# A change to a kernel

A Trainium2 kernel in raw Bass. Each change is traced through the code before it is run; then its result is given, and at the end why.

## The inputs

From the reference program:

~~~python
kernel_name = 'mk_prb_d2_jaxref_r8_a6a3e3'
~~~

The reference program's inputs, by name, type and shape:

~~~text
L0_attn_u: float32 [4, 256, 512]
L0_attn_Lambda_ri: float32 [64, 2]
L0_attn_p_ri: float32 [64, 2]
L0_attn_q_ri: float32 [64, 2]
L0_attn_Vc_ri: float32 [64, 64, 2]
L0_attn_Ct_ri: float32 [1, 64, 2]
L0_attn_Bp: float32 [64, 1]
L0_attn_D: float32 [1]
L0_attn_log_step: float32 [1]
L0_ffn_W_gate: float32 [1376, 512]
L0_ffn_W_up: float32 [1376, 512]
L0_ffn_W_down: float32 [512, 1376]
L1_attn_wq: float32 [512, 6144]
L1_attn_wkv: float32 [512, 8256]
L1_attn_wo: float32 [4096, 512]
L1_ffn_W_base: float32 [512, 512]
L1_ffn_b_base: float32 [512]
L1_ffn_W_gate: float32 [8, 512]
L1_ffn_W_thr: float32 [512]
L1_ffn_b_thr: float32 [1]
L1_ffn_A_w: float32 [8, 16, 512]
L1_ffn_B_w: float32 [8, 512, 16]
~~~

## The kernel

This version passes the check below. Parts that the changes do not touch are left out, as marked.

~~~python
from contextlib import ExitStack
import concourse.bass as bass
from concourse import mybir
P = 128
F32 = mybir.dt.float32
F32R = mybir.dt.float32r
ALU = mybir.AluOpType
ACT = mybir.ActivationFunctionType
AX_X = mybir.AxisListType.X
BATCH, SEQ, DM = 4, 256, 512
TOK = BATCH * SEQ
NT = TOK // P
KD = DM // P
HALF = TOK // 2
TH = NT // 2
# ... lines 16 to 23 left out
NE, RANK = 8, 16
ER = NE * RANK
WC = DM + ER + NE + 2
CUT = 384
# ... lines 28 to 35 left out
         ("S", 4), ("T", 3), ("V", 6), ("V", 7), ("K", 1, 1), ("O", 3)]
for _p, _unit in enumerate([("Q", 2, 0), ("K", 2, 0), ("Q", 2, 1), ("K", 2, 1),
                            ("Q", 3, 0), ("K", 3, 0), ("Q", 3, 1), ("K", 3, 1)], 5):
    START += [("S", _p), ("T", _p - 1), _unit, ("O", _p - 1)]
GROUP = START + [
    ("S", 13), ("T", 12), ("Q", 4, 0), ("O", 12),
    ("S", 14), ("T", 13), ("K", 4, 0), ("O", 13),
    ("S", 15), ("T", 14), ("V", 8), ("O", 14), ("W", 0), ("T", 15), ("V", 9), ("O", 15)] + [("W", t) for t in range(NT)][1:]
LAST_GROUP = START + [
    ("S", 13), ("T", 12), ("A", 0), ("O", 12),
    ("S", 14), ("T", 13), ("A", 1), ("A", 2), ("O", 13),
    ("S", 15), ("T", 14), ("A", 3), ("O", 14), ("A", 4), ("T", 15), ("A", 5), ("O", 15), ("A", 6), ("A", 7)] + [
    ("B", t) for t in range(NT)]
def units(steps):
# ... lines 50 to 56 stand in the diff
          ("N", 14), ("N", 15)]
LAST_SPLITS = [s for s in SPLITS if s[0] != "v" and s not in (("q", 4), ("k", 4))]
NQK = 2 * GH
NVO = GH + KD
RING = 2
def matmul3(nc, out, w_hi, w_lo, x_hi, x_lo, first, last):
    nc.tensor.matmul(out, w_hi, x_hi, start=first, stop=False)
    nc.tensor.matmul(out, w_hi, x_lo, start=False, stop=False)
    return nc.tensor.matmul(out, w_lo, x_hi, start=False, stop=last)
def as_f32(ap):
    return ap.bitcast(F32)
def layer0(nc, sem, shared, ins, ffn_sb, expert_sb, small_sb):
    acc, xT_hi, xT_lo, ident, ident_dram, banks, y_done = shared
    (x, w_gu, w_down, lam, p_ri, q_ri, ct, vc, bp, d_skip, log_step, om_rows, om_cols, tables,
# ... lines 71 to 78 stand in the diff
    wc_stage = tab[:, 0:KD * WC].rearrange("p (k n) -> p k n", k=KD)
# ... lines 80 to 85 stand in the diff
    gw = s4[:, 4, 0:TH * NE].rearrange("p (t e) -> p t e", t=TH)
    x_loaded = [sem(f"x_loaded{t}") for t in range(NT)]
    ident_loaded = sem("ident_loaded")
    gu_loaded = [sem(f"gu_loaded{i}") for i in range(2)]
    wd_loaded = [sem(f"wd_loaded{i}") for i in range(2)]
    s4_loaded = sem("s4_loaded")
    tab_loaded = sem("tab_loaded")
    wc_loaded = sem("wc_loaded")
    bias_loaded = sem("bias_loaded")
    gu_hi_done = sem("gu_hi_done")
    gu_ready = sem("gu_ready")
    gu_used = sem("gu_used")
    wait_passed = sem("wait_passed")
    silu_done = sem("silu_done")
# ... lines 100 to 112 left out
    zeros_set = sem("zeros_set")
# ... lines 114 to 120 left out
    toep_ready = sem("toep_ready")
    x1_done = sem("x1_done")
    comb_hi_done = sem("comb_hi_done")
    comb_ready = sem("comb_ready")
    base_done = sem("base_done")
    hg_done = sem("hg_done")
    base_added = sem("base_added")
    bias_added = sem("bias_added")
    ge_in = sem("ge_in")
    ge_done = sem("ge_done")
    hw_done = sem("hw_done")
    hwT_done = sem("hwT_done")
    hwT_hi_done = sem("hwT_hi_done")
    hwT_lo_done = sem("hwT_lo_done")
# ... lines 135 to 140 stand in the diff
                for j in range(2):
                    n = half * NF + j
                    body(it * 2 + j, n % 2, it + n // 2)
        if end > NF // 2:
            n = half * NF + NF - 1
            body(NF - 1, n % 2, n // 2)
    def sync_program(sp):
        def load_x(t):
            sp.dma_start(acc[:, t, :], x[t * P:(t + 1) * P, :]).then_inc(x_loaded[t], 16)
        def load_gu(f, i, seen):
            sp.wait_ge(gu_ready, seen * 2 + i + 1)
            sp.dma_start(gu_stage[:, i], w_gu[f]).then_inc(gu_loaded[i], 16)
        for t in range(TH):
            load_x(t)
        sp.dma_start(ident[:, :], ident_dram).then_inc(ident_loaded, 16)
# ... lines 156 to 170 left out
        for half in range(2):
# ... lines 172 to 182 left out
        sp.wait_ge(comb_ready, KD + 1)
        sp.wait_ge(xT_done, 2 * NT)
    def gpsimd_program(pool):
        for half in range(2):
            def split_gu(f, i, seen):
                n = seen * 2 + i
                pool.wait_ge(gu_loaded[i], seen * 16 + 16)
                pool.wait_ge(gu_used, n + 1)
                pool.sem_inc(wait_passed, 1)
                nc.gpsimd.tensor_scalar(gu_hi[:, i], gu_stage[:, i], 1.0, 1.0, ALU.mult, ALU.mult).then_inc(gu_hi_done, 1)
                pool.wait_ge(gu_hi_done, n + 1)
                nc.gpsimd.tensor_tensor(gu_lo[:, i], gu_stage[:, i], as_f32(gu_hi[:, i]),
                                        ALU.subtract).then_inc(gu_ready, 1)
            if half:
                ffn_tiles(pool, half, split_gu, 0, 2)
                pool.wait_ge(wc_loaded, 32)
                for k in range(KD):
                    nc.gpsimd.tensor_scalar(wc_hi[:, k], wc_stage[:, k], 1.0, 1.0,
                                            ALU.mult, ALU.mult).then_inc(comb_hi_done, 1)
                    pool.wait_ge(comb_hi_done, k + 1)
                    nc.gpsimd.tensor_tensor(wc_lo[:, k], wc_stage[:, k], as_f32(wc_hi[:, k]),
                                            ALU.subtract).then_inc(comb_ready, 1)
# ... lines 205 to 207 left out
            for c in range(NF):
# ... lines 209 to 215 left out
                nc.gpsimd.tensor_tensor(wd_lo[:, i], wd_stage[:, i], as_f32(wd_hi[:, i]),
                                        ALU.subtract).then_inc(wd_ready, 1)
                if n == 9:
                    pool.wait_ge(toep_copied, 1)
                    nc.gpsimd.affine_select(out=s4[:, 5, 0:P], in_=s4[:, 5, 0:P], compare_op=ALU.is_ge, fill=0.0,
                                            base=0, pattern=[[1, P]], channel_multiplier=-1).then_inc(toep_masked, 1)
        nc.gpsimd.tensor_scalar(wb_hi[:, :], wb_stage, 1.0, 1.0, ALU.mult, ALU.mult).then_inc(comb_hi_done, 1)
        pool.wait_ge(comb_hi_done, KD + 1)
        nc.gpsimd.tensor_tensor(wb_lo[:, :], wb_stage, as_f32(wb_hi[:, :]), ALU.subtract).then_inc(comb_ready, 1)
        pool.wait_ge(bias_loaded, 32)
        for t in range(NT):
            pool.wait_ge(xn_done, NT + t + 1)
            nc.gpsimd.tensor_tensor(acc[:, t, :], acc[:, t, :], bias, ALU.add).then_inc(bias_added, 1)
    def scalar_program(act, ahead):
# ... lines 230 to 234 left out
        def xT_evac(n, bank):
            act.wait_ge(xT_done, n + 1)
            t = n % NT
            nc.scalar.activation(xT_hi[:, :, t * P:(t + 1) * P],
                                 banks[:, bank, :].rearrange("p (k n) -> p k n", k=KD),
                                 ACT.Copy).then_inc(xT_hi_done, 1)
        def ffn(half):
            def silu_tile(f, i, seen):
                n = seen * 2 + i
                act.wait_ge(gu_used, n + 3)
                nc.scalar.activation(work[:, i], banks[:, G + 2 * i], ACT.Silu).then_inc(silu_done, 1)
                act.wait_ge(h_done, n + 3)
                nc.scalar.activation(hT_hi[:, f], work[:, 2 + i], ACT.Copy).then_inc(h_hi_done, 1)
            ffn_tiles(act, half, silu_tile)
        def hg_copy(tiles):
            for n in tiles:
                half, t = n // TH, n % TH
# ... lines 252 to 270 stand in the diff
            xT_evac(t, D + t)
        ffn(0)
        sqrt_var(2)
        for t in range(TH, NT):
            xT_evac(t, G + t - TH)
        act.wait_ge(toep_ready, 1)
        nc.scalar.activation(toep_hi[:, P:], s4[:, 6, :], ACT.Copy).then_inc(toep_ready, 1)
        ffn(1)
        sqrt_var(3)
        for t in range(TH):
            xT_evac(NT + t, G + t)
        sqrt_var(4)
        hg_copy(range(0, 2))
        for t in range(TH, NT):
            xT_evac(NT + t, D + t - TH)
# ... lines 286 to 296 stand in the diff
            chained[0] += 1
            ins.then_inc(dve_chain, 1)
            dve.wait_ge(dve_chain, chained[0])
        nc.vector.memset(gt[:, 8, :], 1.0).then_inc(ones_set, 1)
        dve.sem_inc(h_done, 2)
        dve.sem_inc(gu_ready, 2)
        dve.sem_inc(gu_used, 2)
        nc.vector.memset(as_f32(toep_lo[:, 0:P]), 0.0).then_inc(zeros_set, 1)
        nc.vector.memset(as_f32(toep_hi[:, 0:P]), 0.0)
        def stats(t):
            return nc.vector.bn_stats(st[:, t % TH, :], acc[:, t, :])
        def variance(tiles):
            for t in tiles:
# ... lines 310 to 312 left out
            nc.vector.tensor_scalar(ln[:, 0, js], mv[:, js, 1], EPS, None, ALU.add).then_inc(var_done, 1)
        def inverse_deviation(n, tiles):
# ... lines 315 to 319 left out
            link(nc.vector.tensor_scalar(y, y, -0.5, 1.5, ALU.mult, ALU.add))
            link(nc.vector.tensor_tensor(inv, inv, y, ALU.mult))
        def normalise(tiles):
            for t in tiles:
                j = t % TH
                nc.vector.tensor_scalar(work[:, j], acc[:, t, :], mv[:, j, 0:1], ln[:, 2, j:j + 1],
                                        ALU.subtract, ALU.mult).then_inc(xn_done, 1)
        def norm(n, tiles):
            variance(tiles)
            inverse_deviation(n, tiles)
            normalise(tiles)
# ... lines 331 to 335 left out
        def xT_evac(n, bank):
            dve.wait_ge(xT_hi_done, n + 1)
            cols = slice((n % NT) * P, (n % NT + 1) * P)
            nc.vector.tensor_tensor(xT_lo[:, :, cols], banks[:, bank, :].rearrange("p (k n) -> p k n", k=KD),
                                    as_f32(xT_hi[:, :, cols]), ALU.subtract).then_inc(xT_lo_done, 1)
        def ffn(half, between):
            def h_tile(f, i, seen):
                n = seen * 2 + i
                dve.wait_ge(silu_done, n + 1)
                nc.vector.tensor_tensor(work[:, 2 + i], banks[:, G + 2 * i + 1], work[:, i],
                                        ALU.mult).then_inc(h_done, 1)
                dve.wait_ge(h_hi_done, n + 1)
                nc.vector.tensor_tensor(hT_lo[:, f], work[:, 2 + i], as_f32(hT_hi[:, f]),
                                        ALU.subtract).then_inc(h_lo_done, 1)
            cuts = [0, *sorted(between), NF // 2 + 1]
            for first, end in zip(cuts, cuts[1:]):
                if first in between:
                    between[first]()
                ffn_tiles(dve, half, h_tile, first, end)
        one_m, one_p, w_im, dr, di, sq = (s4[0:NS, i, :] for i in range(6))
        def step_size():
# ... lines 357 to 359 left out
            link(nc.vector.tensor_scalar(n, xx, 1.4426950408889634, 1.5 * 2 ** 23, ALU.mult, ALU.add))
            link(nc.vector.tensor_scalar(n, n, -1.5 * 2 ** 23, None, ALU.add))
            link(nc.vector.scalar_tensor_tensor(r, n, -0.693359375, xx, ALU.mult, ALU.add))
            link(nc.vector.scalar_tensor_tensor(r, n, 2.12194440e-4, r, ALU.mult, ALU.add))
            nc.vector.tensor_scalar(exi[:, :], n, 127.0, 2.0 ** 23, ALU.add, ALU.mult)
            link(nc.vector.tensor_scalar(poly, r, 1 / 5040, 1 / 720, ALU.mult, ALU.add))
            for coef in (1 / 120, 1 / 24, 1 / 6, 1 / 2, 1.0, 1.0):
                link(nc.vector.tensor_scalar(poly, poly, r, coef, ALU.mult, ALU.add))
            link(nc.vector.tensor_scalar(sm[:, 9:10], poly, as_f32(exi[:, :]), 2.0, ALU.mult, ALU.mult))
        def cauchy_d():
            link(nc.vector.tensor_scalar(sm[:, 11:12], sm[:, 0:1], -1.0, None, ALU.mult))
            nc.vector.tensor_scalar(bb[:, 4:5], sm[:, 1:2], -1.0, None, ALU.mult)
            link(nc.vector.tensor_tensor(sm[:, 10:11], sm[:, 11:12], sm[:, 9:10], ALU.subtract))
            link(nc.vector.tensor_scalar(dr, one_m, sm[:, 9:10], None, ALU.mult))
            link(nc.vector.scalar_tensor_tensor(dr, one_p, sm[:, 11:12], dr, ALU.mult, ALU.add))
            link(nc.vector.scalar_tensor_tensor(dr, w_im, sm[:, 1:2], dr, ALU.mult, ALU.add))
            link(nc.vector.tensor_scalar(di, w_im, sm[:, 10:11], None, ALU.mult))
            link(nc.vector.scalar_tensor_tensor(di, one_p, bb[:, 4:5], di, ALU.mult, ALU.add))
        def cauchy_inverse():
            link(nc.vector.tensor_tensor(sq, dr, dr, ALU.mult))
            link(nc.vector.tensor_tensor(one_m, di, di, ALU.mult))
            link(nc.vector.tensor_tensor(sq, sq, one_m, ALU.add))
# ... lines 382 to 384 left out
        def cauchy_numerators():
            for c in range(2):
                link(nc.vector.tensor_tensor(sq[:, 0:NS], vcs[:, c * NS:(c + 1) * NS], bps[:, :], ALU.mult))
                link(nc.vector.tensor_reduce(bb[:, 2 * c:2 * c + 1], sq[:, 0:NS], AX_X, ALU.add))
            nc.vector.tensor_copy(bb[:, 1:2], sm[:, 2:3])
            link(nc.vector.tensor_copy(bb[:, 3:4], sm[:, 3:4]))
            for n, a in enumerate((6, 4)):
                re, im = sm[:, a:a + 1], sm[:, a + 1:a + 2]
                link(nc.vector.tensor_scalar(bb[:, 5:7], bb[:, 0:2], re, None, ALU.mult))
                link(nc.vector.scalar_tensor_tensor(vv[:, 2 * n:2 * n + 2], bb[:, 2:4], im, bb[:, 5:7],
                                                    ALU.mult, ALU.add))
                link(nc.vector.tensor_scalar(bb[:, 5:7], bb[:, 0:2], im, None, ALU.mult))
                link(nc.vector.scalar_tensor_tensor(vv[:, 4 + 2 * n:6 + 2 * n], bb[:, 2:4], re, bb[:, 5:7],
                                                    ALU.mult, ALU.subtract))
# ... lines 399 to 401 left out
        def roots():
            dve.wait_ge(cauchy_done, 1)
            nc.vector.tensor_copy(A[:, :, :], banks[:, D, 0:KD * 8].rearrange("p (t c) -> p t c",
# ... lines 405 to 411 left out
            def cmul(o, u, v, t):
# ... lines 413 to 416 left out
                nc.vector.tensor_tensor(c(o), c(t), c(t + 1), ALU.subtract)
                link(nc.vector.tensor_tensor(c(o + 1), c(t + 2), c(t + 3), ALU.add))
                return c(o), c(o + 1)
            den = cmul(0, (wr, wi), a(3), 8)
            link(nc.vector.tensor_scalar(c(0), c(0), 1.0, None, ALU.add))
# ... lines 422 to 425 left out
            link(nc.vector.tensor_tensor(c(8), c(8), c(9), ALU.add))
# ... lines 427 to 430 left out
            nc.vector.tensor_tensor(c(8), a(0)[0], quo[0], ALU.subtract)
            link(nc.vector.tensor_tensor(c(9), a(0)[1], quo[1], ALU.subtract))
            link(nc.vector.tensor_scalar(cs[:, 8:10, :], cs[:, 8:10, :], 2.0 / DM, None, ALU.mult))
        def phases():
            dve.wait_ge(tab_loaded, 16)
            for t in range(KD):
                re, im = cs[:, 8, t:t + 1], cs[:, 9, t:t + 1]
                nc.vector.tensor_scalar(s4[:, 6, 0:P], cos_t[:, t, 0:P], re, None, ALU.mult)
                link(nc.vector.tensor_scalar(s4[:, 6, P:2 * P], cos_t[:, t, 0:P], im, None, ALU.mult))
                nc.vector.scalar_tensor_tensor(uv[:, 0, t], sin_t[:, t, 0:P], im, s4[:, 6, 0:P], ALU.mult, ALU.add)
                link(nc.vector.scalar_tensor_tensor(uv[:, 1, t], sin_t[:, t, 0:P], re, s4[:, 6, P:2 * P],
                                                    ALU.mult, ALU.subtract))
            dve.sem_inc(uv_done, 1)
        def toeplitz():
            dve.wait_ge(toep_done, 1)
            nc.vector.tensor_copy(s4[:, 5, :], banks[:, G + 1, :]).then_inc(toep_copied, 1)
            dve.wait_ge(toep_masked, 1)
            nc.vector.tensor_copy(s4[:, 6, P:], s4[:, 5, P:])
            nc.vector.scalar_tensor_tensor(s4[:, 6, 0:P], ident[:, :], dsk[:, 0:1], s4[:, 5, 0:P],
                                           ALU.mult, ALU.add).then_inc(toep_ready, 1)
            dve.wait_ge(toep_ready, 2)
            nc.vector.tensor_tensor(toep_lo[:, P:], s4[:, 6, :], as_f32(toep_hi[:, P:]),
                                    ALU.subtract).then_inc(toep_ready, 1)
        def residual(half):
            for t in range(half * TH, half * TH + TH + half):
                if t < half * TH + TH:
                    dve.wait_ge(y_done, t + 1)
                    nc.vector.tensor_tensor(acc[:, t, :], acc[:, t, :], banks[:, D + t % TH, :],
                                            ALU.add).then_inc(x1_done, 1)
                if half and t > TH:
                    dve.wait_ge(x1_done, t)
                    ins = stats(t - 1)
            if half:
                link(ins)
# ... lines 465 to 471 stand in the diff
            nc.vector.tensor_tensor(acc[:, t, CUT:DM], acc[:, t, CUT:DM], banks[:, bank + 1, 0:DM - CUT],
                                    ALU.add).then_inc(base_added, 1)
        def gates(half):
            dve.wait_ge(hg_done, half * TH + TH)
            logits = hg[:, :, ER:ER + NE]
            def wide(i):
                return gt[:, i, :].unsqueeze(2).broadcast_to([P, TH, NE])
            link(nc.vector.tensor_reduce(gt[:, 2, :], logits, AX_X, ALU.max))
            nc.vector.tensor_tensor(ge, logits, wide(2), ALU.subtract).then_inc(ge_in, 1)
            nc.vector.tensor_scalar(gt[:, 0, :], hg[:, :, ER + NE], dsk[:, 1:2], None, ALU.add).then_inc(ge_in, 1)
            dve.wait_ge(ge_done, 2 * half + 2)
            nc.vector.tensor_reduce(gt[:, 3, :], ge, AX_X, ALU.add)
            link(nc.vector.tensor_scalar(gt[:, 4, :], gt[:, 1, :], 1.0, None, ALU.add))
            nc.vector.reciprocal(gt[:, 5, :], gt[:, 3, :])
            link(nc.vector.reciprocal(gt[:, 6, :], gt[:, 4, :]))
            nc.vector.tensor_tensor(gw, ge, wide(5), ALU.mult)
            link(nc.vector.tensor_scalar(gt[:, 6, :], gt[:, 6, :], MAX_THRESHOLD, None, ALU.mult))
            link(nc.vector.tensor_tensor(gw, gw, wide(6), ALU.subtract))
            link(nc.vector.tensor_scalar(gw, gw, 0.0, None, ALU.max))
            link(nc.vector.tensor_reduce(gt[:, 7, :], gw, AX_X, ALU.add))
            link(nc.vector.tensor_scalar(gt[:, 8, :], gt[:, 7, :], 0.0, None, ALU.is_equal))
            link(nc.vector.tensor_tensor(gt[:, 7, :], gt[:, 7, :], gt[:, 8, :], ALU.add))
            link(nc.vector.reciprocal(gt[:, 9, :], gt[:, 7, :]))
# ... lines 495 to 519 stand in the diff
        load_stats(second)
        inverse_deviation(0, first)
# ... lines 522 to 531 stand in the diff
        load_stats(range(TH, NT))
        norm(2, range(TH, NT))
        for t in range(TH, NT):
            xT_evac(t, G + t - TH)
        toeplitz()
        residual(0)
        ffn(1, {})
        for t in range(TH):
            ins = stats(t)
        link(ins)
        norm(3, range(TH))
        for t in range(TH):
            xT_evac(NT + t, G + t)
        residual(1)
        norm(4, range(TH, NT))
        for n in range(2):
            linear_add(n)
        for t in range(TH, NT):
            xT_evac(NT + t, D + t - TH)
        for n in range(2, TH):
            linear_add(n)
# ... lines 553 to 563 stand in the diff
            for k in range(KD):
                ins = nc.tensor.transpose(banks[:, bank, k * P:(k + 1) * P],
                                          work[:, n % TH, k * P:(k + 1) * P], ident[:, :])
            ins.then_inc(xT_done, 1)
        def gate_up(half):
            def tile(f, i, seen):
                n = seen * 2 + i
                pe.wait_ge(gu_ready, n + 3)
                pe.wait_ge(h_done, n + 1)
                for m in range(2):
                    for k in range(KD):
                        cols = slice(half * HALF, (half + 1) * HALF)
                        ins = matmul3(nc, banks[:, G + 2 * i + m], gu_hi[:, i, m, k], gu_lo[:, i, m, k],
                                      xT_hi[:, k, cols], xT_lo[:, k, cols], k == 0, k == KD - 1)
                ins.then_inc(gu_used, 1)
            return tile
        def down(half, chunks):
            for c in chunks:
# ... lines 582 to 584 left out
                for t in range(TH):
                    cols = slice(t * P, (t + 1) * P)
                    ins = matmul3(nc, banks[:, D + t], hT_hi[:, c, cols], hT_lo[:, c, cols],
                                  wd_hi[:, n % 2], wd_lo[:, n % 2], c == 0, False)
                ins.then_inc(wd_used, 1)
        def convolve(half):
            pe.wait_ge(toep_ready, 3)
            for t in range(half * TH, half * TH + TH):
                cols = slice(t * P, (t + 1) * P)
                for j in range(KD):
                    lo = min(j * P, DM - 2 * P)
                    src = slice(P + lo - j * P, P + DM - j * P)
                    ins = matmul3(nc, banks[:, D + t % TH, lo:DM], xT_hi[:, j, cols], xT_lo[:, j, cols],
                                  toep_hi[:, src], toep_lo[:, src], False, j == KD - 1)
# ... lines 599 to 647 stand in the diff
        for t in range(KD):
            out = banks[:, D, 8 * t:8 * t + 8]
            nc.tensor.matmul(out, s4[0:NS, 3, t * P:(t + 1) * P], vv[:, 0:8], start=True, stop=False)
            ins = nc.tensor.matmul(out, s4[0:NS, 4, t * P:(t + 1) * P], vv[:, 8:16], start=False, stop=True)
        ins.then_inc(cauchy_done, 1)
        ffn_tiles(pe, 0, gate_up(0), 5, 6)
        pe.wait_ge(cauchy_read, 1)
        down(0, range(0, 6))
        for t in range(TH, NT):
            transposes(t, G + t - TH)
        down(0, range(6, 8))
        pe.wait_ge(xT_lo_done, NT)
        pe.wait_ge(uv_done, 1)
        for i, table in enumerate((cos_t, sin_t)):
            for t in range(KD):
                ins = nc.tensor.matmul(banks[:, G + 1, :], uv[:, i, t], table[:, t, :],
                                       start=i + t == 0, stop=i * KD + t == 2 * KD - 1)
        ins.then_inc(toep_done, 1)
        down(0, range(8, NF))
        convolve(0)
        ffn_tiles(pe, 1, gate_up(1), 0, 6)
        pe.wait_ge(x1_done, TH)
        down(1, range(0, 6))
        for t in range(TH):
            transposes(NT + t, G + t)
        down(1, range(6, NF))
        convolve(1)
        for n in range(2):
            linear(n)
        pe.wait_ge(x1_done, NT)
        for t in range(TH, NT):
# ... lines 679 to 690 stand in the diff
    w_qk, w_v, w_o, mask_dram, out = ins
    oT_hi, oT_lo, wo_hi, wo_lo = late_sb
    (qT_hi, qT_lo, kT_hi, kT_lo, v_hi, v_lo, q_full, k_full, v_full, p_full, wqk_stage, wvo_stage, wqk_hi, wqk_lo,
     wv_hi, wv_lo, prob, pT_hi, pT_lo, mask, top, total, inv) = attention_sb
    G, S, T, O = 0, 4, 6, 7
    mask_loaded = sem("mask_loaded")
    qk_loaded = [sem(f"qk_loaded{i}") for i in range(RING)]
    vo_loaded = [sem(f"vo_loaded{i}") for i in range(RING)]
    qk_ready = sem("qk_ready")
    vo_ready = sem("vo_ready")
    unit_free = sem("unit_free")
    oT_ready = sem("oT_ready")
    QK0, VO0, FREE0, OT0 = 2 * RING, RING, GBANKS, 1
# ... lines 704 to 730 left out
    def unit_bank(n):
        return banks[:, G + (n - 1) % GBANKS]
# ... lines 733 to 736 left out
    def unit_parts(step, bank):
        if step[0] == "V":
            b = step[1] // 2 % BATCH
            return (bank, v_hi[:, b], v_lo[:, b]), None
        two = slice(2 * step[2], 2 * step[2] + 2)
        tiles = bank.rearrange("p (b r n) -> p b r n", b=2, r=2)
        if step[0] == "Q":
            return (tiles[:, :, 1], qT_hi[:, two], qT_lo[:, two]), (tiles[:, :, 0], q_full[:, two])
        cols = slice(step[2] * HALF, (step[2] + 1) * HALF)
        return (bank, kT_hi[:, cols], kT_lo[:, cols]), (tiles[:, :, 0], k_full[:, two])
# ... lines 747 to 749 left out
    def sync_program(sp):
# ... lines 751 to 767 left out
        for t in range(NT):
            sp.wait_ge(unit_free, (NG - 1) * NU + unit(LAST_GROUP, ("B", t)) + FREE0)
            sp.dma_start(out[t * P:(t + 1) * P, :], acc[:, t, :]).then_inc(out_done, 16)
        sp.wait_ge(out_done, 16 * NT)
    def gpsimd_program(pool):
        def split(src, hi, lo, count, ready):
            nc.gpsimd.tensor_scalar(hi, src, 1.0, 1.0, ALU.mult, ALU.mult).then_inc(split_hi, 1)
            pool.wait_ge(split_hi, count)
            nc.gpsimd.tensor_tensor(lo, src, as_f32(hi), ALU.subtract).then_inc(ready, 1)
        pool.wait_ge(qk_loaded[0], 16)
        for m in range(2):
            split(wqk_stage[:, 0, m], wqk_hi[:, 0, m], wqk_lo[:, 0, m], m + 1, qk_ready)
        for k in range(KD):
            pool.wait_ge(vo_loaded[k % RING], 16 * (k // RING + 1))
            split(wvo_stage[:, k % RING], wv_hi[:, k], wv_lo[:, k], 2 + k + 1, vo_ready)
        def group(g, splits):
            pieces = 2 + KD
            for kind, n in splits:
# ... lines 786 to 805 left out
                split(src, hi, lo, g * (NQK + NVO) + pieces, ready)
        groups(pool, group, SPLITS, LAST_SPLITS)
    def unit_evac_hi(act, n, g, step):
        (src, hi, _), whole = unit_parts(step, unit_bank(n))
        act.wait_ge(unit_done, g * NU + n)
        if whole:
            nc.scalar.activation(whole[1], whole[0], ACT.Copy)
        nc.scalar.activation(hi, src, ACT.Copy).then_inc(unit_hi, 1)
    def unit_evac_lo(dve, n, split_n, g, step):
        (src, hi, lo), _ = unit_parts(step, unit_bank(n))
        dve.wait_ge(unit_hi, g * n_split_units + split_n)
        nc.vector.tensor_tensor(lo, src, as_f32(hi), ALU.subtract).then_inc(unit_free, 1)
# ... lines 818 to 836 left out
    def scalar_program(act):
        def exps(g, p):
            act.wait_ge(s_top, g * PAIRS + p + 1)
            for r, pr, _, _ in row_tiles(p):
# ... lines 841 to 843 left out
        def group(g, steps):
            for step in steps:
# ... lines 846 to 849 left out
                elif step[0] == "T":
                    p = step[1]
                    act.wait_ge(t_done, g * PAIRS + p + 1)
                    nc.scalar.activation(p_full[:, p % 2], banks[:, T, 2 * P:3 * P], ACT.Copy)
                    nc.scalar.activation(pT_hi[:, p % 2], banks[:, T, 0:2 * P], ACT.Copy).then_inc(pT_hi_done, 1)
                    if p + 1 < PAIRS:
                        exps(g, p + 1)
                elif step[0] == "O" and step[1] % 2:
                    h, half = step[1] // BATCH, step[1] % BATCH // 2
                    act.wait_ge(o_done, g * PAIRS + step[1] + 1)
                    nc.scalar.activation(oT_hi[:, h, half * HALF:(half + 1) * HALF], banks[:, O],
                                         ACT.Copy).then_inc(oT_hi_done, 1)
        groups(act, group, GROUP, LAST_GROUP)
    def vector_program(dve):
# ... lines 864 to 866 left out
        def group(g, steps):
            for step in steps:
                if step[0] == "S":
# ... lines 870 to 872 left out
                    for r, pr, sc, ma in row_tiles(p):
                        ins = nc.vector.tensor_tensor_reduce(out=pr, in0=sc, in1=ma, scale=-QK_SCALE, scalar=3e38,
                                                             op0=ALU.add, op1=ALU.min,
# ... lines 876 to 883 left out
                elif step[0] in "WAB":
                    t, n = step[1], unit(steps, step)
                    dve.wait_ge(unit_done, g * NU + n)
                    nc.vector.tensor_tensor(acc[:, t, :], acc[:, t, :], unit_bank(n), ALU.add).then_inc(unit_free, 1)
                elif step[0] == "T":
                    p = step[1]
                    dve.wait_ge(pT_hi_done, g * PAIRS + p + 1)
                    nc.vector.tensor_tensor(pT_lo[:, p % 2], banks[:, T, 0:2 * P],
                                            as_f32(pT_hi[:, p % 2]), ALU.subtract).then_inc(pT_ready, 1)
                    if p + 1 < PAIRS:
                        inverse(g, p + 1)
                elif step[0] == "O" and step[1] % 2:
                    h, half = step[1] // BATCH, step[1] % BATCH // 2
                    cols = slice(half * HALF, (half + 1) * HALF)
                    dve.wait_ge(oT_hi_done, g * (PAIRS // 2) + step[1] // 2 + 1)
                    nc.vector.tensor_tensor(oT_lo[:, h, cols], banks[:, O], as_f32(oT_hi[:, h, cols]),
                                            ALU.subtract).then_inc(oT_ready, 1)
        dve.wait_ge(mask_loaded, 16)
        groups(dve, group, GROUP, LAST_GROUP)
    def project(pe, n, g, step):
        kind, h, half = step
        m, cols = "QK".index(kind), slice(half * HALF, (half + 1) * HALF)
        pe.wait_ge(unit_free, g * NU + n - GBANKS + FREE0)
        pe.wait_ge(qk_ready, g * NQK + 2 * h + m + 1 + QK0)
        for k in range(KD):
            ins = matmul3(nc, unit_bank(n), wqk_hi[:, h % RING, m, k], wqk_lo[:, h % RING, m, k],
                          xT_hi[:, k, cols], xT_lo[:, k, cols], k == 0, k == KD - 1)
        ins.then_inc(unit_done, 1)
    def values_or_output(pe, u, g, step):
        kind, n = step
        cols = slice(n % NT * P, (n % NT + 1) * P)
        pe.wait_ge(unit_free, g * NU + u - GBANKS + FREE0)
        heads = range(GH)
        if kind == "V":
            if n in (0, 1, NT, NT + 1):
                pe.wait_ge(vo_ready, g * NVO + (vo_piece("v", KD - 1) + 1 if n >= NT else KD) + VO0)
            left, right = (xT_hi, xT_lo), (wv_hi, wv_lo)
# ... lines 921 to 925 left out
        for k in heads:
            ins = matmul3(nc, unit_bank(u), left[0][:, k, cols], left[1][:, k, cols],
                          right[0][:, k], right[1][:, k], k == heads.start, k == heads.stop - 1)
        ins.then_inc(unit_done, 1)
    def tensor_program(pe):
        def group(g, steps):
            for step in steps:
# ... lines 933 to 947 left out
                elif kind == "T":
                    pe.wait_ge(norm_done, g * PAIRS + n + 1)
                    for block in range(3):
                        part = slice(block * P, (block + 1) * P)
                        ins = nc.tensor.transpose(banks[:, T, part], prob[:, n % 2, part], ident[:, :])
                    ins.then_inc(t_done, 1)
                elif kind == "O":
# ... lines 955 to 960 left out
                    cols = slice(b % 2 * SEQ, (b % 2 + 1) * SEQ)
                    d = slice(h * DH, (h + 1) * DH)
                    matmul3(nc, banks[:, O, cols], v_hi[:, b, d], v_lo[:, b, d], pT_hi[:, n % 2], pT_lo[:, n % 2],
                            True, False)
                    ins = nc.tensor.matmul(banks[:, O, cols.start + P:cols.stop], v_full[:, b, d], p_full[:, n % 2],
# ... lines 966 to 977 left out
def build(nc, x, w_gu, w_down, lam, p_ri, q_ri, ct, vc, bp, d_skip, log_step, om_rows, om_cols, tables,
          w_comb, b_base, b_thr, w_expb, w_qk, w_v, w_o, identity, mask, out):
    with ExitStack() as ctx:
        def place(stack, *tensors):
            return [stack.enter_context(nc.sbuf_tensor(name, shape, dt)) for name, shape, dt in tensors]
        def split(name, shape):
            return (f"{name}_hi", shape, F32R), (f"{name}_lo", shape, F32R)
        def sem(name):
            return ctx.enter_context(nc.semaphore(name))
        acc, xT_hi, xT_lo, ident = place(ctx, ("acc", [P, NT, DM], F32), *split("xT", [P, KD, TOK]),
                                         ("ident", [P, P], F32))
        small_sb = place(ctx, ("vcs", [NS, 2 * NS], F32), ("bps", [NS, NS], F32), ("sm", [NS, 12], F32),
                         ("ex", [NS, 4], F32), ("exi", [NS, 1], mybir.dt.int32), ("bb", [NS, 8], F32),
                         ("vv", [NS, 16], F32), ("omc", [P, 2, KD], F32), ("cs", [P, 12, KD], F32),
                         ("A", [P, KD, 8], F32), ("dsk", [P, 2], F32), ("st", [P, TH, 6], F32),
                         ("mv", [P, TH, 2], F32), ("ln", [P, 4, TH], F32), ("gt", [P, 10, TH], F32))
# ... lines 994 to 1002 stand in the diff
                           ("work", [P, 4, DM], F32), *split("toep", [P, P + DM]),
                           ("tab", [P, 2 * KD * DM], F32))
        attention_sb = place(ctx, *split("qT", [P, BATCH, P]), *split("kT", [P, TOK]),
                             *split("v", [P, BATCH, GH * DH]), ("q_full", [P, BATCH, P], F32),
                             ("k_full", [P, BATCH, P], F32), ("v_full", [P, BATCH, GH * DH], F32),
                             ("p_full", [P, 2, P], F32),
                             ("wqk_stage", [P, RING, 2, KD, DH], F32), ("wvo_stage", [P, RING, DM], F32),
                             *split("wqk", [P, RING, 2, KD, DH]), *split("wv", [P, KD, GH * DH]),
                             ("prob", [P, 2, 3 * P], F32),
                             *split("pT", [P, 2, 2 * P]), ("mask", [P, 2 * P], F32),
                             ("top", [P, 2, 2], F32), ("total", [P, 2, 2], F32), ("inv", [P, 2, 2], F32))
        banks = ctx.enter_context(nc.psum_tensor("banks", [P, 8, DM], F32))
        shared = (acc, xT_hi, xT_lo, ident, identity, banks, sem("y_done"))
        (sync_0, gpsimd_0, scalar_0, vector_0, tensor_0) = layer0(
            nc, sem, shared, (x, w_gu, w_down, lam, p_ri, q_ri, ct, vc, bp, d_skip, log_step, om_rows, om_cols,
                              tables, w_comb, b_base, b_thr, w_expb), ffn_sb, expert_sb, small_sb)
# ... lines 1019 to 1022 left out
        def _(sp):
# ... lines 1024 to 1026 left out
        def _(pool):
# ... lines 1028 to 1030 left out
        def _(act):
            scalar_0(act, lambda *part: scalar_ahead(act, *part))
            scalar_1(act)
        @block.vector
        def _(dve):
            credits(dve)
            vector_0(dve, lambda *part: vector_ahead(dve, *part))
            vector_1(dve)
        @block.tensor
        def _(pe):
            tensor_0(pe, lambda *part: tensor_ahead(pe, *part))
            tensor_1(pe)
def constants():
    import numpy as np
    f = np.arange(DM)
    w = np.exp(-2j * np.pi * f / DM)
    om_rows = np.stack([1 - w.real, 1 + w.real, w.imag]).astype(np.float32)
    om_cols = np.stack([1 + w.real, w.imag]).astype(np.float32).reshape(2, KD, P).transpose(2, 0, 1)
    turn = 2 * np.pi * (f[:, None] * f[None, :] % DM) / DM
    tables = np.stack([np.cos(turn), np.sin(turn)]).astype(np.float32)
    tables = tables.reshape(2, KD, P, DM).transpose(2, 0, 1, 3).reshape(P, 2 * KD * DM)
# ... lines 1052 to 1055 left out
def layout(a):
# ... lines 1057 to 1061 left out
    wq = a["L1_attn_wq"].reshape(DM, HEADS, 192)[:, :, :DH].reshape(DM, HEADS * DH)
    wk, wv = a["L1_attn_wkv"][:, :HEADS * DH], a["L1_attn_wkv"][:, HEADS * DH:2 * HEADS * DH]
    comb = np.concatenate([a["L1_ffn_W_base"], a["L1_ffn_A_w"].reshape(ER, DM), a["L1_ffn_W_gate"],
                           a["L1_ffn_W_thr"][None], np.zeros((1, DM), np.float32)])
    return {
        "x": a["L0_attn_u"].reshape(TOK, DM),
        "w_gu": np.stack([chunks(gate, NF), chunks(up, NF)], axis=2),
        "w_down": down.T.reshape(NF, P, DM),
# ... lines 1070 to 1072 left out
        "w_comb": comb.T.reshape(KD, P, WC), "b_base": a["L1_ffn_b_base"], "b_thr": a["L1_ffn_b_thr"],
        "w_expb": a["L1_ffn_B_w"].transpose(0, 2, 1).reshape(ER, DM),
        "w_qk": np.stack([chunks(wq, HEADS), chunks(wk, HEADS)], axis=2),
        "w_v": wv.reshape(KD, P, NG, GH * DH).transpose(2, 0, 1, 3),
        "w_o": a["L1_attn_wo"].reshape(HEADS, DH, DM),
# ... lines 1078 to 1080 left out
def kernel(**inputs):
# ... lines 1082 to 1090 left out
    out = nc.dram_tensor("out", (TOK, DM), F32, kind="ExternalOutput").ap()
    build(nc, *args, out)
    r = run_bass_kernel_spmd(nc, [arrays], core_ids=[0])
    return r.results[0]["out"].reshape(BATCH, SEQ, DM)
~~~

## The check

Each version is built for the chip and then run in the instruction-level simulator with its race detector on. The run must end, and the outputs must be finite and agree with the reference within bounds. A version can fail by a data race, a semaphore race, a deadlock, NaN or inf, wrong values, a read of memory that it has not written, or a refusal by the build. The simulator fills memory that was never written with NaN and refuses most reads of bytes that still belong to an earlier tile.

## Change 1, to the kernel above

~~~diff
--- before.py
+++ after.py
@@ -50,7 +50,7 @@
     return [s for s in steps if s[0] in "QKVWAB"]
 NU = len(units(GROUP))
 GBANKS = 4
-WARM_UP = 11
+WARM_UP = 17, 10
 SPLITS = [("q", 1), ("k", 1), ("N", 0), ("o", 0), ("N", 1), ("q", 2), ("N", 2), ("k", 2), ("N", 3), ("o", 1),
           ("N", 4), ("o", 2), ("N", 5), ("q", 3), ("N", 6), ("k", 3), ("N", 7), ("o", 3), ("N", 8), ("v", 0),
           ("N", 9), ("v", 1), ("N", 10), ("q", 4), ("N", 11), ("v", 2), ("N", 12), ("k", 4), ("N", 13), ("v", 3),
@@ -71,8 +71,7 @@
      w_comb, b_base, b_thr, w_expb) = ins
     G, D = 0, 4
     (hT_hi, hT_lo, gu_stage, gu_hi, gu_lo, wd_stage, wd_hi, wd_lo, work, toep_hi, toep_lo, tab) = ffn_sb
-    wc_hi, wc_lo, wb_hi, wb_lo, s4, hwT_hi, hwT_lo, uv_place = expert_sb
-    uv = uv_place[:, 0:2 * KD * P].rearrange("p (a t j) -> p a t j", a=2, t=KD)
+    wc_hi, wc_lo, wb_hi, wb_lo, s4, hwT_hi, hwT_lo, _ = expert_sb
     vcs, bps, sm, ex, exi, bb, vv, omc, cs, A, dsk, st, mv, ln, gt = small_sb
     cos_t = tab[:, 0:KD * DM].rearrange("p (t l) -> p t l", t=KD)
     sin_t = tab[:, KD * DM:].rearrange("p (t l) -> p t l", t=KD)
@@ -80,6 +79,7 @@
     wb_stage = tab[:, KD * WC:KD * WC + DM]
     bias = s4[:, 7, :]
     om = s4[0:NS, 0:3, :]
+    uv = s4[:, 0:2, :].rearrange("p a (t j) -> p a t j", t=KD)
     hg = s4[:, 0:2, :].rearrange("p a b -> p (a b)")[:, 0:TH * (WC - DM)].rearrange("p (t n) -> p t n", t=TH)
     hw = s4[:, 2, :].rearrange("p (t n) -> p t n", t=TH)
     ge = s4[:, 3, 0:TH * NE].rearrange("p (t e) -> p t e", t=TH)
@@ -135,6 +135,10 @@
     moe_done = sem("moe_done")
     moe_added = sem("moe_added")
     dve_chain = sem("dve_chain")
+    def linear_bank(n):
+        return G + 2 * (n % 2) if n < NT - 2 else D + 2 * (n % 2)
+    def expert_bank(n):
+        return D + 1 + n % 3
     def ffn_tiles(eng, half, body, first=0, end=NF // 2 + 1):
         if first < min(end, NF // 2):
             with eng.Fori(first, min(end, NF // 2)) as it:
@@ -252,19 +256,18 @@
                 act.wait_ge(base_done, n + 1)
                 if half:
                     act.wait_ge(hw_done, 1)
-                nc.scalar.activation(hg[:, t, :], banks[:, G + 2 * (n % 2) + 1, DM - CUT:WC - CUT],
+                nc.scalar.activation(hg[:, t, :], banks[:, linear_bank(n) + 1, DM - CUT:WC - CUT],
                                      ACT.Copy).then_inc(hg_done, 1)
         def gate_exps(half):
             act.wait_ge(ge_in, 2 * half + 2)
             nc.scalar.activation(ge, ge, ACT.Exp).then_inc(ge_done, 1)
             nc.scalar.activation(gt[:, 1, :], gt[:, 0, :], ACT.Exp, scale=-1.0).then_inc(ge_done, 1)
         def hwT_evac(half):
-            for t in range(TH):
-                n = half * TH + t
-                act.wait_ge(hwT_done, n + 1)
-                if n >= 2:
-                    act.wait_ge(moe_done, n - 1)
-                nc.scalar.activation(hwT_hi[:, t % 2], banks[:, D + t % 2, 0:P], ACT.Copy).then_inc(hwT_hi_done, 1)
+            act.wait_ge(hwT_done, half + 1)
+            if half:
+                act.wait_ge(moe_done, TH)
+            nc.scalar.activation(hwT_hi[:, :], banks[:, D, :].rearrange("p (t n) -> p t n", t=TH),
+                                 ACT.Copy).then_inc(hwT_hi_done, 1)
         sqrt_var(0, slice(0, 2))
         sqrt_var(1, slice(2, TH))
         for t in range(TH):
@@ -286,11 +289,12 @@
         hg_copy(range(2, TH))
         gate_exps(0)
         hg_copy(range(TH, NT))
-        ahead(0, 2)
+        gate_exps(1)
+        ahead(0, 1)
         hwT_evac(0)
-        gate_exps(1)
+        ahead(1, 2)
+        hwT_evac(1)
         ahead(2, 4)
-        hwT_evac(1)
     def vector_program(dve, ahead):
         chained = [0]
         def link(ins):
@@ -465,7 +469,7 @@
             else:
                 dve.wait_ge(x1_done, TH)
         def linear_add(n):
-            t, bank = n, G + 2 * (n % 2)
+            t, bank = n, linear_bank(n)
             dve.wait_ge(hg_done, n + 1)
             dve.wait_ge(bias_added, n + 1)
             nc.vector.tensor_tensor(acc[:, t, 0:CUT], acc[:, t, 0:CUT], banks[:, bank, 0:CUT], ALU.add)
@@ -495,25 +499,21 @@
             link(nc.vector.tensor_scalar(gt[:, 9, :], gt[:, 9, :], SCALING, None, ALU.mult))
             link(nc.vector.tensor_tensor(gw, gw, wide(9), ALU.mult))
             if half:
-                dve.wait_ge(hwT_done, TH)
+                dve.wait_ge(hwT_done, 1)
             for t in range(TH):
                 ins = nc.vector.tensor_tensor(hw[:, t, :].rearrange("p (e r) -> p e r", e=NE),
                                               hg[:, t, 0:ER].rearrange("p (e r) -> p e r", e=NE),
                                               gw[:, t, :].unsqueeze(2).broadcast_to([P, NE, RANK]), ALU.mult)
             ins.then_inc(hw_done, 1)
+        def hwT_evac(half):
+            dve.wait_ge(hwT_hi_done, half + 1)
+            nc.vector.tensor_tensor(hwT_lo[:, :], banks[:, D, :].rearrange("p (t n) -> p t n", t=TH),
+                                    as_f32(hwT_hi[:, :]), ALU.subtract).then_inc(hwT_lo_done, 1)
         def experts_add(half):
-            for t in range(TH):
-                n = half * TH + t
-                dve.wait_ge(hwT_hi_done, n + 1)
-                nc.vector.tensor_tensor(hwT_lo[:, t % 2], banks[:, D + t % 2, 0:P],
-                                        as_f32(hwT_hi[:, t % 2]), ALU.subtract).then_inc(hwT_lo_done, 1)
-                if t:
-                    expert_out(n - 1)
-            expert_out(half * TH + TH - 1)
-        def expert_out(n):
-            dve.wait_ge(moe_done, n + 1)
-            nc.vector.tensor_tensor(acc[:, n, :], acc[:, n, :], banks[:, D + 2 + n % 2, :],
-                                    ALU.add).then_inc(moe_added, 1)
+            for n in range(half * TH, half * TH + TH):
+                dve.wait_ge(moe_done, n + 1)
+                nc.vector.tensor_tensor(acc[:, n, :], acc[:, n, :], banks[:, expert_bank(n), :],
+                                        ALU.add).then_inc(moe_added, 1)
         first, second = range(0, 2), range(2, TH)
         load_stats(first)
         variance(first)
@@ -522,10 +522,10 @@
         normalise(first)
         variance(second)
         inverse_deviation(1, second)
-        normalise(second[:1])
-        xT_evac(0, D)
-        normalise(second[1:])
-        for t in range(1, TH):
+        for t in first:
+            xT_evac(t, D + t)
+        normalise(second)
+        for t in second:
             xT_evac(t, D + t)
         ffn(0, {1: step_size, 2: cauchy_d, 3: cauchy_inverse, 4: cauchy_numerators, 5: roots})
         phases()
@@ -553,11 +553,14 @@
         gates(0)
         for n in range(TH, NT):
             linear_add(n)
+        gates(1)
+        hwT_evac(0)
         ahead(0, 2)
         experts_add(0)
-        gates(1)
-        ahead(2, 4)
+        hwT_evac(1)
+        ahead(2, 3)
         experts_add(1)
+        ahead(3, 4)
     def tensor_program(pe, ahead):
         def transposes(n, bank):
             pe.wait_ge(xn_done, n + 1)
@@ -599,49 +602,56 @@
                 ins.then_inc(y_done, 1)
         def linear(n):
             cols = slice(n * P, (n + 1) * P)
-            bank = G + 2 * (n % 2)
+            bank = linear_bank(n)
             pe.wait_ge(comb_ready, KD)
             pe.wait_ge(xT_lo_done, NT + max(n + 1, TH))
-            if n >= 2:
+            if 2 <= n < NT - 2:
                 pe.wait_ge(base_added, n - 1)
             for b, part in ((bank, slice(0, CUT)), (bank + 1, slice(CUT, WC))):
                 for k in range(KD):
                     ins = matmul3(nc, banks[:, b, 0:part.stop - part.start], xT_hi[:, k, cols], xT_lo[:, k, cols],
                                   wc_hi[:, k, part], wc_lo[:, k, part], k == 0, k == KD - 1)
             ins.then_inc(base_done, 1)
+        def gated_transposes(half):
+            pe.wait_ge(hw_done, half + 1)
+            pe.wait_ge(*((hwT_lo_done, 1) if half else (base_added, NT - 1)))
+            for t in range(TH):
+                ins = nc.tensor.transpose(banks[:, D, t * P:(t + 1) * P], hw[:, t, :], ident[:, :])
+            ins.then_inc(hwT_done, 1)
         def experts(half):
-            for t in range(TH + 1):
+            pe.wait_ge(hwT_lo_done, half + 1)
+            pe.wait_ge(comb_ready, KD + 1)
+            pe.wait_ge(base_added, NT)
+            for t in range(TH):
                 n = half * TH + t
-                if t < TH:
-                    pe.wait_ge(hw_done, half + 1)
-                    if n >= 2:
-                        pe.wait_ge(hwT_lo_done, n - 1)
-                    nc.tensor.transpose(banks[:, D + t % 2, 0:P], hw[:, t, :], ident[:, :]).then_inc(hwT_done, 1)
-                if t:
-                    expert_product(n - 1)
-        def expert_product(n):
-            i = n % 2
-            pe.wait_ge(hwT_lo_done, n + 1)
-            pe.wait_ge(comb_ready, KD + 1)
-            if n >= 2:
-                pe.wait_ge(moe_added, n - 1)
-            matmul3(nc, banks[:, D + 2 + i], hwT_hi[:, i], hwT_lo[:, i], wb_hi[:, :], wb_lo[:, :],
-                    True, True).then_inc(moe_done, 1)
-        pe.wait_ge(zeros_set, 1)
-        for _ in range(WARM_UP):
-            nc.tensor.matmul(banks[:, G, 0:P], as_f32(toep_lo[:, 0:P]), as_f32(toep_lo[:, 0:P]), start=True, stop=True)
-        pe.wait_ge(ident_loaded, 16)
-        for t in range(TH):
-            transposes(t, D + t)
-        pe.wait_ge(gu_ready, 3)
-        for part in range(2):
+                if n >= 3:
+                    pe.wait_ge(moe_added, n - 2)
+                matmul3(nc, banks[:, expert_bank(n), :], hwT_hi[:, t], hwT_lo[:, t], wb_hi[:, :], wb_lo[:, :],
+                        True, True).then_inc(moe_done, 1)
+        def warm_up(count):
+            for _ in range(count):
+                nc.tensor.matmul(banks[:, G + 3, 0:P], as_f32(toep_lo[:, 0:P]), as_f32(toep_lo[:, 0:P]),
+                                 start=True, stop=True)
+        def first_tile(m, part):
             cols = slice(part * (HALF // 2), (part + 1) * (HALF // 2))
             pe.wait_ge(xT_lo_done, (part + 1) * TH // 2)
-            for m in range(2):
-                for k in range(KD):
-                    ins = matmul3(nc, banks[:, G + m, cols], gu_hi[:, 0, m, k], gu_lo[:, 0, m, k],
-                                  xT_hi[:, k, cols], xT_lo[:, k, cols], k == 0, k == KD - 1)
-        ins.then_inc(gu_used, 1)
+            for k in range(KD):
+                ins = matmul3(nc, banks[:, G + m, cols], gu_hi[:, 0, m, k], gu_lo[:, 0, m, k],
+                              xT_hi[:, k, cols], xT_lo[:, k, cols], k == 0, k == KD - 1)
+            return ins
+        pe.wait_ge(zeros_set, 1)
+        warm_up(WARM_UP[0])
+        pe.wait_ge(ident_loaded, 16)
+        for t in range(2):
+            transposes(t, D + t)
+        warm_up(WARM_UP[1])
+        pe.wait_ge(gu_ready, 3)
+        first_tile(0, 0)
+        for t in range(2, TH):
+            transposes(t, D + t)
+        first_tile(1, 0)
+        first_tile(0, 1)
+        first_tile(1, 1).then_inc(gu_used, 1)
         gate_up(0)(1, 1, 0)
         ffn_tiles(pe, 0, gate_up(0), 1, 5)
         pe.wait_ge(cauchy_in, 1)
@@ -679,12 +689,16 @@
             transposes(NT + t, D + t - TH)
         for n in range(2, NT):
             linear(n)
-        pe.wait_ge(base_added, NT - 1)
-        ahead(0, 2)
+        pe.wait_ge(base_added, NT - 2)
+        ahead(0, 1)
+        gated_transposes(0)
+        ahead(1, 2)
         experts(0)
-        pe.wait_ge(base_added, NT)
-        ahead(2, 4)
+        gated_transposes(1)
+        ahead(2, 3)
         experts(1)
+        ahead(3, 4)
+        pe.wait_ge(moe_added, NT)
     return sync_program, gpsimd_program, scalar_program, vector_program, tensor_program
 def attention(nc, sem, shared, ins, late_sb, attention_sb):
     acc, xT_hi, xT_lo, ident, ident_dram, banks, y_done = shared
@@ -994,9 +1008,9 @@
         with ExitStack() as late:
             late_sb = place(late, *split("oT", [P, GH, TOK]), *split("wo", [P, GH, DM]))
         shared_bytes = 4 * 2 * (GH * TOK + GH * DM)
-        expert_bytes = 4 * (2 * KD * WC + 2 * DM + 8 * DM + 2 * 2 * P)
+        expert_bytes = 4 * (2 * KD * WC + 2 * DM + 8 * DM + 2 * TH * P)
         expert_sb = place(ctx, *split("wc", [P, KD, WC]), *split("wb", [P, DM]), ("s4", [P, 8, DM], F32),
-                          *split("hwT", [P, 2, P]), ("uv", [P, (shared_bytes - expert_bytes) // 4], F32))
+                          *split("hwT", [P, TH, P]), ("rest", [P, (shared_bytes - expert_bytes) // 4], F32))
         with ExitStack() as early:
             ffn_sb = place(early, *split("hT", [P, NF, HALF]), ("gu_stage", [P, 2, 2, KD, P], F32),
                            *split("gu", [P, 2, 2, KD, P]), ("wd_stage", [P, 2, DM], F32), *split("wd", [P, 2, DM]),
~~~

### Trace

1. Diff hunks in order.
- `WARM_UP` becomes a pair.
- `uv` moves from `uv_place` to `s4[:, 0:2, :]`, and the tail tensor is unnamed.
- `linear_bank` and `expert_bank` are added.
- `hg_copy` uses `linear_bank`, and ACT `hwT_evac` handles one whole bank per half.
- ACT order changes: `gate_exps(1)` moves ahead of the first `ahead`.
- DVE `linear_add` bank, the `hwT_done` wait, `hwT_evac` and `experts_add` change.
- DVE start order: `xT_evac` 0 and 1 come before `normalise(second)`.
- DVE tail order changes.
- PE gets new `linear`, `gated_transposes`, `experts`, `warm_up` and `first_tile`.
- PE tail order changes, with a final `moe_added` wait.
- Allocation: `hwT` grows to [P, TH, P], and `rest` absorbs the growth.

2. Space. `rest` is `(shared_bytes - expert_bytes) // 4`, so does it stay positive? WC = 512+128+8+2 = 650. With GH = 4 (NQK=2*GH; heads 0..3 appear in START and head 4 opens the next group), shared is 8*(4096+2048) = 49152. Expert is 4*(5200+1024+4096+1024) = 45376. That leaves 944 floats, and the total is unchanged.

3. `uv` shape and lifetime. `s4[:, 0:2, :]` split as (t j) gives 4 x 128 in each plane, which fits. Rows 0 and 1 held `one_m` and `one_p`. Their last printed uses are in `cauchy_d` and `cauchy_inverse`, on DVE and linked. `phases` runs after `ffn(0, ...)`, later on DVE. PE reads only `s4[0:NS, 3..4]` for Cauchy. The next writer is ACT `hg_copy(0)`, behind `base_done` 1, which PE raises after the `uv` matmuls in its own order. Writes inside `phases` go to `s4[:, 6]` and `uv`, which are disjoint. All 128 partitions of `uv` are written before `uv_done`. The om load DMA is left out; DVE has consumed its rows by then.

4. PE start. `warm_up(17)` writes bank G+3 and reads `toep_lo[:, 0:P]`, set under `zeros_set`. No engine reads bank 3 until `gate_up(0)(1, 1, 0)` writes it with start=True, on the same engine. Could this start deadlock?
- PE transposes 0 and 1 need `xn_done` 1 and 2, from `normalise(first)`.
- `first_tile(0, 0)` needs `xT_lo_done` 2. DVE now evacuates 0 and 1 before `normalise(second)`, after ACT `xT_evac`, which needs only `xT_done` 1 and 2.
- Transposes 2 and 3 need `xn_done` 3 and 4, which come next on DVE and do not depend on later PE work.
- `first_tile(·, 1)` needs `xT_lo_done` 4.

No cycle forms.

5. Accumulation in `first_tile`. Bank G has part 0, then part 1, in disjoint columns. Does part 1's start clear an open group? Part 0's four k steps finished within the call, so nothing adds to it later; cleared bits leave its data. G+1 is the same. Only the last call raises `gu_used` to 3, and `silu_tile` n=0 waits `n + 3` = 3. Matmuls complete in program order, so both banks are complete.

6. `linear` banks. n=0..5 alternate 0/1 and 2/3; n=6 uses 4/5; n=7 uses 6/7.
- n=2 waits `base_added` 1, so bank 0/1 is free. n=5 waits 4, so n=3 is done.
- n=6 drops that wait. Banks 4 and 5 last held tiles 12 and 13. The wait is `xT_lo_done` 8+7 = 15, which covers 13 and 14.
- n=7 waits 16, covering tiles 14 and 15 in banks 6 and 7.

`xT_lo` follows `xT_hi`, so ACT's reads are closed too. `hg_copy` and `linear_add` use the same function, and DVE waits `hg_done` before reading bank+1.

7. `ahead(0, 1)` on PE writes unit bank 0 after `base_added` 6, and n=0..5 were the only G users. Units 2 to 4 take banks 1 to 3, also free.

8. `gated_transposes(0)` writes bank 4 after `hw_done` 1 and `base_added` 7. Tile 6 (banks 4/5) is added, and ACT read it before that. DVE may be adding tile 7 from banks 6/7, which is another bank. Half 1 waits `hwT_lo_done` 1: DVE read bank 4 only after `hwT_hi_done` 1, so both readers are finished.

9. `experts` banks: n=0→5, 1→6, 2→7, 3→5, 4→6, 7→6. The start waits `base_added` 8, freeing 5..7. n=3 waits `moe_added` 1 (tile 0), n=4 waits 2 (tile 1), n=7 waits 5 (tile 4). DVE's add uses the same function. The add of tile n and the product of n+1 sit in different banks.

10. `hwT` buffers. ACT half 1 waits `hwT_done` 2 and `moe_done` 4, so PE has finished reading all four slices of half 0. DVE `hwT_lo` half 1 follows `hwT_hi_done` 2, hence the same condition. `experts(1)` waits `hwT_lo_done` 2. The operands are four runs of 128 from one fp32 bank to SBUF, legal for ACT and DVE.

11. `hw` and `hg` reuse. `gates(1)` waits `hwT_done` 1 before rewriting `hw`; the counter now rises once per half, on the fourth transpose, so 1 means all four reads. `hg_copy(4)` keeps `hw_done` 1. `ge` is rewritten by `gates(1)` after DVE consumed it, and ACT waits `ge_in` 4.

12. Tail order as a schedule.
- PE: a1, GT0, a2, E0, GT1, a3, E1, a4, wait.
- ACT: exps1, a1, H0, a2, H1, a3 and a4.
- DVE: gates1, L0, a1 and a2, add0, L1, a3, add1, a4.

`gates(1)` needs GT0, which needs a1 on PE. That needs `qk_ready` from gpsimd, whose printed waits are on loads and bias adds, not on experts. It also needs `base_added` 7, finished before `gates(1)`. ACT's exps1 needs DVE's `ge_in`, raised before the `hwT_done` wait. DVE L0 needs ACT H0, after ACT a1, whose unit is already issued. E0 at n=3 needs add 0, after DVE a2; PE issued a2 before E0. GT1 needs `hw_done` 2, done. H1 needs E0. L1 then opens E1, independent of a3. DVE a3 needs ACT a3 after H1, and PE a3 precedes E1. E1's n=4 needs `moe_added` 2, already met; n=7 needs 5, and tile 4 can be added. a4 closes last. Credits: unit 4 needs `unit_free` 4, the initial four. No cycle. The bodies of the `ahead` helpers are left out; single-unit ranges are assumed to mean what the pairs did.

13. Attention after the tail. S is bank 4, T bank 6, O bank 7. PE's final `moe_added` 8 means no expert add still reads 5..7, and `hwT_lo_done` 2 closes bank 4.

14. Overlay. `wo_lo` spans bytes 40960..49152 of the shared region, and `hwT` now 41280..45376. Can gpsimd's ("o", 0) split land while PE reads `hwT`? SPLITS puts ("N", 0) before ("o", 0). N 0 normalises pair 0, whose scores come from PE after its final `moe_added` wait and from DVE work after `experts_add(1)`. The exact N wait is left out, but its data depends on that. `oT` writes come at O steps, later still. `gw`, `ge` and `bias` are finished by the same order.

15. Weighing. No fault was found. The riskiest new access is the whole-bank rewrite of `hwT_hi` in half 1 with PE still multiplying, closed by `act.wait_ge(moe_done, TH)`. Next is linear 6 and 7 in D banks without `base_added`, closed by `xT_lo_done` 15 and 16. What remains is the unseen helper code. The forecast is a pass.

Verdict before the run: it passes the check (chance of passing: 88 in 100).

### Result

The version passed the check.

## Why change 1 passed

A near version failed with a data race:

~~~text
PsumBankConflict: PSUM bank conflict (core 0): PE WRITE(banks) and the earlier DVE READ(banks) both use PSUM bank 5, partitions 0-31, and nothing orders them: the earlier instruction is DVE instruction #319 and engine PE is only synchronized with DVE instructions through #317.
Prior Instruction I-2234 : DVE TensorTensor wait:S[moe_done]>=7 out=[dt.float32@acc_set+3072:[[4096, 128], [1, 512]]] in=[dt.float32@acc_set+3072:[[4096, 128], [1, 512]], dt.float32@banks_set+2560:[[4096, 128], [1, 512]]] op=AluOpType.add  update:S[moe_added]++1
[cut]
~~~

From that version to this one:

~~~diff
--- before.py
+++ after.py
@@ -293,7 +293,7 @@
         ahead(0, 1)
         hwT_evac(0)
-        ahead(1, 3)
+        ahead(1, 2)
         hwT_evac(1)
-        ahead(3, 4)
+        ahead(2, 4)
     def vector_program(dve, ahead):
         chained = [0]
@@ -558,8 +558,8 @@
         ahead(0, 2)
         experts_add(0)
+        hwT_evac(1)
         ahead(2, 3)
-        hwT_evac(1)
+        experts_add(1)
         ahead(3, 4)
-        experts_add(1)
     def tensor_program(pe, ahead):
         def transposes(n, bank):
@@ -695,8 +695,9 @@
         ahead(1, 2)
         experts(0)
+        gated_transposes(1)
         ahead(2, 3)
-        gated_transposes(1)
+        experts(1)
         ahead(3, 4)
-        experts(1)
+        pe.wait_ge(moe_added, NT)
     return sync_program, gpsimd_program, scalar_program, vector_program, tensor_program
 def attention(nc, sem, shared, ins, late_sb, attention_sb):
~~~

The easiest place to break was the hand-over of the D banks from `experts(1)` to attention. `expert_bank(n)` is 5 + n % 3, so tile 6 lands in bank 5. Inside `experts`, the last product waits `moe_added` 5, which covers adds 0 to 4 only; nothing there orders PE after adds 5, 6 and 7. Attention has `G, S, T, O = 0, 4, 6, 7`, so scores likely fill banks 4 and 5.

The new `pe.wait_ge(moe_added, NT)` at PE's tail holds all eight adds before attention's own writes. The near version lacked it. Its message names a DVE add with `wait:S[moe_done]>=7`, which is tile 6, reading bank 5, as instruction #319. PE was synchronised only through #317, which fits tile 4's add, the one behind `moe_added` 5. The PE instruction is cut; it is likely a score matmul.

Before change 1 the products went to `D + 2 + i`, banks 6 and 7. Transposes used 4 and 5, released by `hwT_lo_done`, so early scores did not meet an unfinished add.

The deciding rule is in the PSUM skill page and the message: two engines must not touch one bank and quadrant unordered.

On a chip. No chip run of this version is shown, and a pass in the simulator leaves that open.

The trace in hindsight. The forecast was right. Step 13 decided it, closing banks 5 to 7 with `moe_added` 8. Its "S is bank 4" gives only the start: the message shows PE writing bank 5, and the score lines are left out.

Step 12 has one false statement: gpsimd's "printed waits are on loads and bias adds". They also include `xn_done`, `gu_used` and `toep_copied`, and the bias adds are work it does; the absence of a wait on the experts still holds.

The other numbers recount correctly, among them 944 floats, bytes 41280 to 45376, and the `expert_bank` values. Steps 12 and 14 rested on left-out `ahead` helpers and the N wait, and step 2 inferred GH; the pass settles these for the simulator.

To carry over. When a change moves results to other PSUM banks, check the last reader of each bank against the next phase's first writer there, not only the reuse waits inside the loop, whose final count leaves the last few reads uncovered.
